# A change to a kernel

A Trainium2 kernel in raw Bass. Each change is traced through the code before it is run; then its result is given, and at the end why.

## The inputs

From the reference program:

~~~python
kernel_name = 'mk_seq_preln_d1_jaxref_r4_e9fa6a'
~~~

The reference program's inputs, by name, type and shape:

~~~text
L0_attn_x: float32 [2, 2048, 256]
L0_attn_Wq: float32 [256, 256]
L0_attn_bq: float32 [256]
L0_attn_Wk: float32 [256, 256]
L0_attn_bk: float32 [256]
L0_attn_Wv: float32 [256, 256]
L0_attn_bv: float32 [256]
L0_attn_Wo: float32 [256, 256]
L0_attn_bo: float32 [256]
L0_ffn_rW1: float32 [256, 512]
L0_ffn_rb1: float32 [512]
L0_ffn_rW2: float32 [512, 4]
L0_ffn_rb2: float32 [4]
L0_ffn_We1: float32 [4, 256, 1024]
L0_ffn_be1: float32 [4, 1024]
L0_ffn_We2: float32 [4, 1024, 256]
L0_ffn_be2: float32 [4, 256]
~~~

## The kernel

This version passes the check below. Parts that the changes do not touch are left out, as marked.

~~~python
from contextlib import ExitStack
import numpy as np
import concourse.bass as bass
from concourse import mybir
F32 = mybir.dt.float32
F32R = mybir.dt.float32r
BF16 = mybir.dt.bfloat16
ALU = mybir.AluOpType
ACT = mybir.ActivationFunctionType
AXIS = mybir.AxisListType
P = 128
BATCH, SEQ, DIM = 2, 2048, 256
HEADS = 16
HD = DIM // HEADS
TOKENS = BATCH * SEQ
TILES = TOKENS // P
BT = 4
BLOCK = BT * P
BLOCKS = TOKENS // BLOCK
BPS = SEQ // BLOCK
ST = SEQ // P
KD = DIM // P
NHEADS = BATCH * HEADS
EXPERTS, HIDDEN, RHID = 4, 1024, 512
MH = HIDDEN // P
MR = RHID // P
JUMP, LOCAL_STRENGTH, WINDOW, EPS = 0.6, 0.4, 3, 1e-10
LN_EPS = 1e-5
PIECES = 3
PIECE_RUNS = (3, 2, 1)
STACK = HD * sum(PIECE_RUNS)
SROWS = STACK + PIECES
WIN = P + 2 * WINDOW
BAND = BT * WIN + 2 * WINDOW
LOOK = 20
SHIFT_AT = 13
QUAD = 32
GATE_STEPS = 13
def ds(start, size):
    return bass.ds(start, size)
def twice(engine, pairs, body):
    with engine.Fori(0, pairs - 1) as i:
        body(i, False)
    body(pairs - 1, True)
def wait_apart(engine, count, sem, value, held, held_value):
    if isinstance(value, int):
        engine.wait_ge(sem, value)
    else:
        engine.reg_mov(count, value)
        engine.wait_ge(held, held_value)
        engine.wait_ge(sem, count)
def project(nc, ctx, dram, keep):
    def sb(name, shape, dt=F32):
        return ctx.enter_context(nc.sbuf_tensor(name, shape, dt))
    def sem(name):
        return ctx.enter_context(nc.semaphore(name))
    x_sb, v_sb, ident = keep["x"], keep["v"], keep["ident"]
# ... lines 58 to 70 left out
    psum = ctx.enter_context(nc.psum_tensor("psum_project", [P, 8, BLOCK], F32))
# ... lines 72 to 92 left out
    CONSTS = 9
    block = ctx.enter_context(nc.Block())
    @block.sync
    def _(sp):
        for dst, src in (
            (ident[:], dram["ident"]), (keep["jump"][:], dram["jump"]),
            (w["q"][:], dram["wqT"].rearrange("(k p) n -> p k n", p=P)),
            (w["k"][:], dram["wkT"].rearrange("(k p) n -> p k n", p=P)),
            (w["v"][:], dram["wvT"].rearrange("(k p) n -> p k n", p=P)),
            (bias_qk[:, 0, :], dram["bq"]),
            (bias_qk[:, 1, :], dram["bk"]),
            (bias_v[:], dram["bv"].rearrange("(o f) -> o f", o=1).partition_broadcast(P)),
            (bias_o[:], dram["bo"].rearrange("(o f) -> o f", o=1).partition_broadcast(P)),
        ):
            sp.dma_start(dst, src).then_inc(const_in, 16)
        with sp.Fori(0, pairs) as i:
            for u in range(2):
                t = (2 * i + u) * BT
                sp.wait_ge(x_in[u], 16 * i)
                sp.dma_start(x_sb[:, ds(t, BT), :],
                             dram["x"].rearrange("(n p) f -> p n f", p=P)[:, ds(t, BT), :]).then_inc(x_in[u], 16)
        with sp.Fori(0, pairs) as i:
            for u in range(2):
                blk = 2 * i + u
                for qk in range(2):
                    for m in range(KD):
                        sp.wait_ge(piece3[m], 2 * blk + qk + 1)
                        head = (blk // BPS) * HEADS + m * (HEADS // KD)
                        for c in range(PIECES):
                            dst = dram["qk_pieces"][qk, ds(head, HEADS // KD), c, :, ds((blk % BPS) * BLOCK, BLOCK)]
                            sp.dma_start(dst, pieces[u][:, qk, c, m, :]).then_inc(stored[u], 16)
        for u in range(2):
            sp.wait_ge(stored[u], 16 * 2 * KD * PIECES * pairs)
    @block.gpsimd
    def _(pool):
        nc.gpsimd.memset(half[:], -0.5).then_inc(const_set, 1)
        nc.gpsimd.memset(v_sb[:, :, 0, :], 0.0).then_inc(const_set, 1)
        nc.gpsimd.memset(v_sb[:, :, ST + 1, :], 0.0).then_inc(const_set, 1)
        pool.wait_ge(const_set, 3)
        def rstds(i, last):
            for u in range(2):
                pool.wait_ge(var_ready[u], i + 1)
                nc.gpsimd.tensor_tensor(rstd[u][:], var[u][:], half[:], ALU.pow).then_inc(rstd_ready[u], 1)
        with pool.Fori(0, pairs) as i:
            rstds(i, False)
        pool.wait_ge(const_in, 16 * CONSTS)
        for u in range(2):
            pool.wait_ge(xn_ready[u], pairs)
        nc.gpsimd.tensor_tensor(x_sb[:], x_sb[:], bias_o[:].unsqueeze(1).broadcast_to([P, TILES, DIM]),
                                ALU.add).then_inc(const_set, 1)
    @block.vector
    def _(dve):
        STEPS = 2
        count = dve.alloc_register("project_count")
# ... lines 147 to 159 left out
        def normalise(i, u):
            blk = 2 * i + u
            dve.wait_ge(rstd_ready[u], i + 1)
            dve.wait_ge(t_ready[u], i)
            for t in range(BT):
                last = nc.vector.tensor_scalar(xn[u][:, t, :], x_sb[:, ds(blk * BT + t, 1), :].squeeze(1),
                                               mv[u][:, t, 0:1], rstd[u][:, t:t + 1], ALU.subtract, ALU.mult)
            last.then_inc(xn_ready[u], 1)
# ... lines 168 to 194 left out
        def body(i, last):
            norm(i, 1)
            normalise(i, 1)
            evacuate(i, 0)
            if not last:
                norm(i + 1, 0)
                normalise(i + 1, 0)
            evacuate(i, 1)
        twice(dve, pairs, body)
    @block.scalar
    def _(act):
        act.wait_ge(const_in, 16 * CONSTS)
        def copy_T(i, u):
            act.wait_ge(t_ready[u], i + 1)
            nc.scalar.activation(xnT[u][:], ps_t[u], ACT.Copy).then_inc(xnT_ready[u], 1)
        def first_pieces(i, u):
            blk = 2 * i + u
            act.wait_ge(stored[u], 16 * 2 * KD * PIECES * i)
            for qk in range(2):
                for m in range(KD):
                    act.wait_ge(qk_ready[m], 2 * blk + qk + 1)
                    nc.scalar.activation(pieces[u][:, qk, 0, m, :], ps_qk[m], ACT.Identity,
                                         bias=bias_qk[:, qk, m:m + 1]).then_inc(piece1[m], 1)
        copy_T(0, 0)
        def body(i, last):
            copy_T(i, 1)
            first_pieces(i, 0)
            if not last:
                copy_T(i + 1, 0)
            first_pieces(i, 1)
        twice(act, pairs, body)
    @block.tensor
    def _(pe):
        pe.wait_ge(const_in, 16 * CONSTS)
        def transposes(i, u):
            pe.wait_ge(xn_ready[u], i + 1)
            pe.wait_ge(xnT_ready[u], i)
            for k in range(KD):
                for t in range(BT):
                    last = nc.tensor.transpose(ps_t[u][:, k, t * P:(t + 1) * P],
                                               xn[u][:, t, k * P:(k + 1) * P], ident[:])
            last.then_inc(t_ready[u], 1)
        def products(i, u):
            blk = 2 * i + u
            pe.wait_ge(xnT_ready[u], i + 1)
            for vb in range(2):
                pe.wait_ge(v_read[vb], blk)
                for t in range(2):
                    for k in range(KD):
                        last = nc.tensor.matmul(ps_v[vb][:, t * DIM:(t + 1) * DIM],
                                                xnT[u][:, k, (2 * vb + t) * P:(2 * vb + t + 1) * P],
                                                w["v"][:, k, :], start=k == 0, stop=k == KD - 1)
                last.then_inc(v_ready[vb], 1)
            for qk in range(2):
                for m in range(KD):
                    pe.wait_ge(qk_read[m], 2 * blk + qk)
                    for k in range(KD):
                        last = nc.tensor.matmul(ps_qk[m], w["qk"[qk]][:, k, m * P:(m + 1) * P], xnT[u][:, k, :],
                                                start=k == 0, stop=k == KD - 1)
                    last.then_inc(qk_ready[m], 1)
        transposes(0, 0)
        def body(i, last):
            transposes(i, 1)
            products(i, 0)
            if not last:
                transposes(i + 1, 0)
            products(i, 1)
        twice(pe, pairs, body)
def attend(nc, ctx, dram, keep):
    def sb(name, shape, dt=F32):
        return ctx.enter_context(nc.sbuf_tensor(name, shape, dt))
    def sem(name):
        return ctx.enter_context(nc.semaphore(name))
    v_sb, o_sb, ident, ident16 = keep["v"], keep["o"], keep["ident"], keep["ident16"]
    max_q = [sb(f"max_q{u}", [STACK, SEQ], BF16) for u in range(2)]
    max_k = [sb(f"max_k{u}", [STACK, SEQ], BF16) for u in range(2)]
    score_q = [sb(f"score_q{u}", [SROWS, SEQ], BF16) for u in range(2)]
    score_k = [sb(f"score_k{u}", [SROWS, SEQ], BF16) for u in range(2)]
    v_ones = [sb(f"v_ones{u}", [P, ST, QUAD]) for u in range(2)]
    probs = [sb(f"probs{c}", [P, SEQ]) for c in range(2)]
    heads_sb = sb("heads_sb", [P, BLOCK])
    part_max = sb("part_max", [P, ST, BPS])
    neg_max = sb("neg_max", [P, ST])
    shift = sb("shift", [P, PIECES, ST], BF16)
    shift_rest = sb("shift_rest", [P, ST])
    shift_row = sb("shift_row", [PIECES * ST, P], BF16)
    inv_sum = sb("inv_sum", [P, ST])
    psum = ctx.enter_context(nc.psum_tensor("psum_attend", [P, 8, BLOCK], F32))
    ps_s = [psum[:, 0:2, :], psum[:, 2:4, :]]
    ps_m = [psum[:, 4, :], psum[:, 5, :]]
    ps_o = psum[:, 6, :]
    ps_tr = psum[:, 7, :]
    ps_shift = ps_tr[0:PIECES * ST, 0:P // 2].bitcast(BF16)
    ones_set = sem("ones_set")
    max_in = [sem(f"max_in{u}") for u in range(2)]
    score_in = [sem(f"score_in{u}") for u in range(2)]
    shift_in = [sem(f"shift_in{u}") for u in range(2)]
    v_in = [sem(f"v_in{u}") for u in range(2)]
    m_ready = [sem(f"m_ready{c}") for c in range(2)]
    m_read = [sem(f"m_read{c}") for c in range(2)]
    shift_step, shift_ready = sem("shift_step"), sem("shift_ready")
    shift_tr, shift_copied = sem("shift_tr"), sem("shift_copied")
    s_ready = [sem(f"s_ready{c}") for c in range(2)]
    exp_done = [sem(f"exp_done{c}") for c in range(2)]
    pv_done = [sem(f"pv_done{c}") for c in range(2)]
    o_copied, o_tr, o_inv, o_read = sem("o_copied"), sem("o_tr"), sem("o_inv"), sem("o_read")
    pairs = NHEADS // 2
    LOADS = 2 * len(PIECE_RUNS)
    block = ctx.enter_context(nc.Block())
    @block.sync
    def _(sp):
        def load(q_stack, k_stack, n, signal):
            row = 0
            for j, run in enumerate(PIECE_RUNS):
                span = slice(row, row + run * HD)
                sp.dma_start(q_stack[span, :], dram["qk_pieces"][0, ds(n, 1), 0:run, :, :].squeeze(0)
                             ).then_inc(signal, 16)
                sp.dma_start(k_stack[span, :], dram["qk_pieces"][1, ds(n, 1), j:j + 1, :, :].squeeze(0)
                             .broadcast_to([run, HD, SEQ])).then_inc(signal, 16)
                row += run * HD
        def load_shift(m, u):
            sp.wait_ge(shift_copied, m + 1)
            for c in range(PIECES):
                sp.dma_start(score_q[u][STACK + c:STACK + c + 1, :].rearrange("o (t q) -> o t q", q=P),
                             shift_row[c * ST:(c + 1) * ST, :]).then_inc(shift_in[u], 16)
        load(max_q[0], max_k[0], 0, max_in[0])
        load(max_q[1], max_k[1], 1, max_in[1])
        load(score_q[0], score_k[0], 0, score_in[0])
        load(score_q[1], score_k[1], 1, score_in[1])
        load_shift(0, 0)
        def body(i, last):
            for u in range(2):
                n = 2 * i + u
                if not last:
                    sp.wait_ge(m_ready[1], 2 * ST * (n + 1))
                    load(max_q[u], max_k[u], n + 2, max_in[u])
                if not (last and u):
                    load_shift(n + 1, 1 - u)
                if not last:
                    sp.wait_ge(s_ready[1], ST * (n + 1))
                    load(score_q[u], score_k[u], n + 2, score_in[u])
        twice(sp, pairs, body)
    @block.gpsimd
    def _(pool):
        for u in range(2):
            nc.gpsimd.memset(v_ones[u][:], 1.0).then_inc(ones_set, 1)
            pool.wait_ge(ones_set, 2 * u + 1)
            nc.gpsimd.memset(score_k[u][STACK:SROWS, :], 1.0).then_inc(ones_set, 1)
            pool.wait_ge(ones_set, 2 * u + 2)
        nc.gpsimd.tensor_copy(ident16[:], ident[:]).then_inc(ones_set, 1)
        pool.wait_ge(ones_set, 5)
        def stage(n, u):
            nc.gpsimd.tensor_copy(v_ones[u][:, :, 0:HD], v_sb[:, ds(n, 1), 1:ST + 1, :].squeeze(1)
                                  ).then_inc(v_in[u], 1)
        stage(0, 0)
        pool.wait_ge(v_in[0], 1)
        stage(1, 1)
        with pool.Fori(0, pairs - 1) as i:
            for u in range(2):
                n = 2 * i + u
                pool.wait_ge(pv_done[1], ST // 2 * (n + 1))
                pool.wait_ge(v_in[1 - u], i + 1 + u)
                stage(n + 2, u)
    @block.vector
    def _(dve):
        SHIFT_STEPS = 5
        def maxima(g, t):
            for c in range(BPS):
                dve.wait_ge(m_ready[c % 2], 2 * g + c // 2 + 1)
                nc.vector.tensor_reduce(part_max[:, t, c:c + 1], ps_m[c % 2], axis=AXIS.X, op=ALU.max
                                        ).then_inc(m_read[c % 2], 1)
        def split_shift(m):
            for c in range(2):
                dve.wait_ge(m_read[c], 2 * ST * (m + 1))
            base = SHIFT_STEPS * m
            nc.vector.tensor_reduce(neg_max[:], part_max[:], axis=AXIS.X, op=ALU.max, negate=True
                                    ).then_inc(shift_step, 1)
            dve.wait_ge(shift_step, base + 1)
            dve.wait_ge(shift_tr, m)
            nc.vector.tensor_copy(shift[:, 0, :], neg_max[:]).then_inc(shift_step, 1)
            dve.wait_ge(shift_step, base + 2)
            nc.vector.tensor_tensor(shift_rest[:], neg_max[:], shift[:, 0, :], ALU.subtract).then_inc(shift_step, 1)
            dve.wait_ge(shift_step, base + 3)
            nc.vector.tensor_copy(shift[:, 1, :], shift_rest[:]).then_inc(shift_step, 1)
            dve.wait_ge(shift_step, base + 4)
            nc.vector.tensor_tensor(neg_max[:], shift_rest[:], shift[:, 1, :], ALU.subtract).then_inc(shift_step, 1)
            dve.wait_ge(shift_step, base + 5)
            nc.vector.tensor_copy(shift[:, 2, :], neg_max[:]).then_inc(shift_ready, 1)
        def normalise(n):
            tr = ps_tr.rearrange("p (c b e) -> p c b e", c=BT, b=BPS)
            dve.wait_ge(o_tr, n + 1)
            nc.vector.reciprocal(inv_sum[:].rearrange("p (c b) -> p c b", c=BT), tr[:, :, :, HD]
                                 ).then_inc(o_inv, 1)
            dve.wait_ge(o_inv, n + 1)
            out = o_sb[:, ds(n, 1), :, :].squeeze(1).rearrange("p (b c) d -> p c b d", c=BT)
            nc.vector.tensor_tensor(out, tr[:, :, :, 0:HD],
                                    inv_sum[:].rearrange("p (c b) -> p c b", c=BT).unsqueeze(3)
                                    .broadcast_to([P, BT, BPS, HD]), ALU.mult).then_inc(o_read, 1)
        for t in range(ST):
            maxima(t, t)
        split_shift(0)
        for t in range(LOOK - ST):
            maxima(ST + t, t)
        def body(i, last):
            for u in range(2):
                n = 2 * i + u
                for kb in range(ST):
                    ahead = kb + LOOK - ST
                    if not (last and u + ahead // ST > 0):
                        maxima(ST * (n + 1) + ahead, ahead % ST)
                    if ahead == ST - 1 and not (last and u):
                        split_shift(n + 1)
                normalise(n)
        twice(dve, pairs, body)
    @block.scalar
    def _(act):
        def exp(n, kb, c):
            g = ST * n + kb
            act.wait_ge(s_ready[c], g + 1)
            if c == 0:
                act.wait_ge(pv_done[kb % 2], ST // 2 * n + kb // 2)
            nc.scalar.activation(probs[kb % 2][:, c * 2 * BLOCK:(c + 1) * 2 * BLOCK], ps_s[c], ACT.Exp,
                                 scale=float(HD) ** -0.5).then_inc(exp_done[c], 1)
        def copy_shift(m):
            act.wait_ge(shift_tr, m + 1)
            nc.scalar.activation(shift_row[:], ps_shift, ACT.Copy).then_inc(shift_copied, 1)
        copy_shift(0)
        exp(0, 0, 0)
        def body(i, last):
            for u in range(2):
                n = 2 * i + u
                exp(n, 0, 1)
                for kb in range(1, ST):
                    exp(n, kb, 0)
                    if kb == SHIFT_AT and not (last and u):
                        act.wait_ge(shift_in[u], 16 * PIECES * (i + 1))
                        copy_shift(n + 1)
                    exp(n, kb, 1)
                if not (last and u):
                    exp(n + 1, 0, 0)
                act.wait_ge(pv_done[1], ST // 2 * (n + 1))
                act.wait_ge(o_tr, n)
                nc.scalar.activation(heads_sb[:], ps_o, ACT.Copy).then_inc(o_copied, 1)
        twice(act, pairs, body)
    @block.tensor
    def _(pe):
        def maxima(g, t, u, cs):
            for c in cs:
                pe.wait_ge(m_read[c % 2], 2 * g + c // 2)
                last = nc.tensor.matmul(ps_m[c % 2], max_q[u][:, t * P:(t + 1) * P],
                                        max_k[u][:, c * BLOCK:(c + 1) * BLOCK], start=True, stop=True)
                last.then_inc(m_ready[c % 2], 1)
        def scores(g, kb, u, c):
            pe.wait_ge(exp_done[c], g)
            for j in range(2):
                last = nc.tensor.matmul(ps_s[c][:, j, :], score_k[u][:, kb * P:(kb + 1) * P],
                                        score_q[u][:, (2 * c + j) * BLOCK:(2 * c + j + 1) * BLOCK],
                                        start=True, stop=True)
            last.then_inc(s_ready[c], 1)
        def values(n, kb, u):
            pe.wait_ge(exp_done[1], ST * n + kb + 1)
            if kb == 0:
                pe.wait_ge(o_copied, n)
            for j in range(BPS):
                last = nc.tensor.matmul(ps_o[QUAD * j:QUAD * (j + 1), :], v_ones[u][:, kb, :],
                                        probs[kb % 2][:, j * BLOCK:(j + 1) * BLOCK],
                                        start=kb == 0, stop=kb == ST - 1)
            last.then_inc(pv_done[kb % 2], 1)
        count = pe.alloc_register("attend_count")
        def transpose_shift(m):
            if not isinstance(m, int) or m > 0:
                pe.wait_ge(o_read, m - 1)
            wait_apart(pe, count, shift_ready, m + 1, ones_set, 5)
            nc.tensor.transpose(ps_shift, shift[:].rearrange("p c t -> p (c t)"), ident16[:]).then_inc(shift_tr, 1)
        pe.wait_ge(ones_set, 5)
        pe.wait_ge(max_in[0], 16 * LOADS)
        for t in range(ST):
            maxima(t, t, 0, range(BPS))
        pe.wait_ge(max_in[1], 16 * LOADS)
        for t in range(LOOK - ST):
            maxima(ST + t, t, 1, range(BPS))
            if t == 0:
                transpose_shift(0)
        pe.wait_ge(score_in[0], 16 * LOADS)
        pe.wait_ge(shift_in[0], 16 * PIECES)
        for c in range(2):
            scores(0, 0, 0, c)
        def body(i, last):
            for u in range(2):
                n = 2 * i + u
                pe.wait_ge(v_in[u], i + 1)
                for kb in range(ST):
                    ahead = kb + LOOK - ST
                    mu = (u + 1 + ahead // ST) % 2
                    ahead_of_end = last and u + ahead // ST > 0
                    no_next = last and u == 1 and kb == ST - 1
                    if ahead == ST and not ahead_of_end:
                        pe.wait_ge(max_in[mu], 16 * LOADS * (i + 2))
                    if kb == SHIFT_AT and not (last and u):
                        transpose_shift(n + 1)
                    if kb == ST - 1 and not no_next:
                        pe.wait_ge(score_in[1 - u], 16 * LOADS * (i + 1 + u))
                        pe.wait_ge(shift_in[1 - u], 16 * PIECES * (i + 1 + u))
                    for c in range(2):
                        if c == 1 and kb == ST - 1:
                            values(n, kb, u)
                        if not no_next:
                            scores(ST * n + kb + 1, (kb + 1) % ST, u if kb < ST - 1 else 1 - u, c)
                        if not ahead_of_end:
                            maxima(ST * (n + 1) + ahead, ahead % ST, mu, range(2 * c, 2 * c + 2))
                    if kb < ST - 1:
                        values(n, kb, u)
                pe.wait_ge(o_copied, n + 1)
                pe.wait_ge(o_read, n)
                pe.wait_ge(shift_copied, n + (1 if last and u else 2))
                for c in range(BT):
                    last_mm = nc.tensor.transpose(ps_tr[:, c * P:(c + 1) * P], heads_sb[:, c * P:(c + 1) * P],
                                                  ident[:])
                last_mm.then_inc(o_tr, 1)
        twice(pe, pairs, body)
def route(nc, ctx, dram, keep):
    def sb(name, shape, dt=F32):
        return ctx.enter_context(nc.sbuf_tensor(name, shape, dt))
    def sem(name):
        return ctx.enter_context(nc.semaphore(name))
    x_sb, v_sb, o_sb, ident, jump = (keep[n] for n in ("x", "v", "o", "ident", "jump"))
# ... lines 521 to 528 left out
    o_st = sb("o_st", [P, BT, DIM])
# ... lines 530 to 540 left out
    psum = ctx.enter_context(nc.psum_tensor("psum_route", [P, 8, BLOCK], F32))
# ... lines 542 to 556 left out
    CONSTS = 4
    block = ctx.enter_context(nc.Block())
    def steps(engine, first, second):
        first(0)
        with engine.Fori(0, BLOCKS - 1) as i:
            first(i + 1)
            second(i)
        second(BLOCKS - 1)
    @block.sync
    def _(sp):
        for dst, src in ((w_r1, dram["rW1"].rearrange("(k p) n -> p k n", p=P)),
                         (w_o[:], dram["woT"].rearrange("(k p) n -> p k n", p=P)),
                         (w_r2[:], dram["rW2"].rearrange("(k p) n -> p k n", p=P)),
                         (b_r1[:], dram["rb1"])):
            sp.dma_start(dst, src).then_inc(const_in, 16)
        with sp.Fori(0, BLOCKS) as i:
            sp.wait_ge(a_ready[KD - 1], i)
            sp.dma_start(band[:], dram["band"][ds(i % BPS, 1)].squeeze(0)).then_inc(band_in, 16)
    @block.gpsimd
    def _(pool):
        nc.gpsimd.memset(half[:], -0.5).then_inc(half_set, 1)
        pool.wait_ge(half_set, 1)
        with pool.Fori(0, BLOCKS) as i:
            pool.wait_ge(var_ready, i + 1)
            nc.gpsimd.tensor_tensor(rstd[:], var[:], half[:], ALU.pow).then_inc(rstd_ready, 1)
    @block.scalar
    def _(act):
        def stage(i):
            heads, kt = (i // BPS) * HEADS, (i % BPS) * BT
            act.wait_ge(a_ready[KD - 1], i)
            def tiles(src, at, n):
                return src[:, ds(heads, HEADS), ds(at, n), :].rearrange("p h t d -> p t h d")
            def to(dst):
                return dst[:].rearrange("p t (h d) -> p t h d", d=HD)
            nc.scalar.activation(to(o_st), tiles(o_sb, kt, BT), ACT.Copy)
            nc.scalar.activation(to(v_st), tiles(v_sb, kt + 1, BT), ACT.Copy)
            for p0, p1, at in ((0, 64, kt + BT + 1), (64, 96, kt + BT + 1), (96, P, kt)):
                last = nc.scalar.activation(v_halo[p0:p1, :].rearrange("p (h d) -> p h d", d=HD),
                                            v_sb[p0:p1, ds(heads, HEADS), ds(at, 1), :].squeeze(2), ACT.Copy)
            last.then_inc(staged, 1)
        def first(i):
            for m in range(KD):
                act.wait_ge(a_ready[m], i + 1)
                if m == 0:
                    act.wait_ge(o_ready, i)
                nc.scalar.activation(attnT[:, m, :], ps_a[m], ACT.Copy).then_inc(a_copied[m], 1)
        def second(i):
            act.wait_ge(t_ready, i + 1)
            nc.scalar.activation(xT_hi[:, :, ds(i * BLOCK, BLOCK)], ps_t, ACT.Copy).then_inc(hi_ready, 1)
            for m in range(MR):
                act.wait_ge(r_ready[m], i + 1)
                nc.scalar.activation(rh[:, m, :], ps_r[m % 2], ACT.Gelu, bias=b_r1[:, m:m + 1]
                                     ).then_inc(rh_ready[m], 1)
            act.wait_ge(lg_ready, i + 1)
            nc.scalar.activation(logitsT[:], ps_r[0], ACT.Copy).then_inc(lg_copied, 1)
        act.wait_ge(const_in, 16 * CONSTS)
        nc.scalar.activation(w_r1_hi[:], w_r1, ACT.Copy).then_inc(w_hi, 1)
        act.wait_ge(w_lo, 1)
        stage(0)
        first(0)
        with act.Fori(0, BLOCKS - 1) as i:
            stage(i + 1)
            first(i + 1)
            second(i)
        second(BLOCKS - 1)
    @block.vector
    def _(dve):
        count = dve.alloc_register("route_count")
        dve.wait_ge(w_hi, 1)
        nc.vector.tensor_tensor(w_r1_lo[:], w_r1, w_r1_hi[:].bitcast(F32), ALU.subtract).then_inc(w_lo, 1)
        def first(i):
            tiles = ds(i * BT, BT)
            dve.wait_ge(o_ready, i + 1)
            nc.vector.tensor_tensor(x_sb[:, tiles, :].rearrange("p t f -> p (t f)"),
                                    ps_w.rearrange("p b f -> p (b f)"),
                                    x_sb[:, tiles, :].rearrange("p t f -> p (t f)"), ALU.add).then_inc(residual, 1)
            wait_apart(dve, count, residual, i + 1, w_lo, 1)
            for t in range(BT):
                last = nc.vector.bn_stats(stats[:, t, :], x_sb[:, ds(i * BT + t, 1), :].squeeze(1))
            last.then_inc(stat_step, 1)
            wait_apart(dve, count, stat_step, 2 * i + 1, w_lo, 1)
            for t in range(BT):
                last = nc.vector.bn_aggr(mv[:, t, :], stats[:, t, :])
            last.then_inc(stat_step, 1)
            dve.wait_ge(stat_step, 2 * i + 2)
            nc.vector.tensor_scalar_add(var[:], mv[:, :, 1], LN_EPS).then_inc(var_ready, 1)
            dve.wait_ge(rstd_ready, i + 1)
            dve.wait_ge(t_ready, i)
            for t in range(BT):
                last = nc.vector.tensor_scalar(xn[:, t, :], x_sb[:, ds(i * BT + t, 1), :].squeeze(1),
                                               mv[:, t, 0:1], rstd[:, t:t + 1], ALU.subtract, ALU.mult)
            last.then_inc(xn_ready, 1)
        def second(i):
            cols = ds(i * BLOCK, BLOCK)
            dve.wait_ge(hi_ready, i + 1)
            nc.vector.tensor_tensor(xT_lo[:, :, cols], ps_t, xT_hi[:, :, cols].bitcast(F32), ALU.subtract
                                    ).then_inc(lo_ready, 1)
            dve.wait_ge(lg_tr, i + 1)
            nc.vector.tensor_reduce(logits[:, ds(i * BT, BT), :],
                                    ps_r[1].rearrange("p (c j e) -> p c e j", c=BT, j=MR)[:, :, 0:EXPERTS, :],
                                    axis=AXIS.X, op=ALU.add).then_inc(lg_read, 1)
        first(0)
        with dve.Fori(0, BLOCKS - 1) as i:
            first(i + 1)
            second(i)
        second(BLOCKS - 1)
# ... lines 663 to 727 left out
def experts(nc, ctx, dram, keep):
    def sb(name, shape, dt=F32):
        return ctx.enter_context(nc.sbuf_tensor(name, shape, dt))
    def sem(name):
        return ctx.enter_context(nc.semaphore(name))
# ... lines 733 to 740 left out
    before = sb("before", [P, 2, EXPERTS, EXPERTS])
# ... lines 742 to 744 left out
    NT = [P, TILES]
# ... lines 746 to 751 left out
    psum = ctx.enter_context(nc.psum_tensor("psum_experts", [P, 8, BLOCK], F32))
# ... lines 753 to 765 left out
    CONSTS = 4
    block = ctx.enter_context(nc.Block())
    @block.sync
    def _(sp):
        for e in range(EXPERTS):
            sp.wait_ge(lo_set, 2 * e)
            sp.dma_start(raw1[:], dram["We1"][e].rearrange("(k p) n -> p k n", p=P)).then_inc(raw_in, 16)
            sp.dma_start(raw2[:], dram["We2"][e].rearrange("(k p) n -> p k n", p=P)).then_inc(raw_in, 16)
            if e == 0:
                for dst, src in ((b1[:], dram["be1"]), (b2[:], dram["be2"].rearrange("(o e) f -> o e f", o=1)
                                                        .partition_broadcast(P)),
                                 (b_r2[:], dram["rb2"].rearrange("(o e) -> o e", o=1).partition_broadcast(P)),
                                 (before[:], dram["before"].rearrange("(o c) e j -> o c e j", o=1)
                                  .partition_broadcast(P))):
                    sp.dma_start(dst, src).then_inc(const_in, 16)
        with sp.Fori(0, BLOCKS) as i:
            sp.wait_ge(acc_done, (EXPERTS - 1) * BLOCKS + i + 1)
            sp.dma_start(dram["out"].rearrange("(n p) f -> p n f", p=P)[:, ds(i * BT, BT), :],
                         x_sb[:, ds(i * BT, BT), :]).then_inc(out_stored, 16)
        sp.wait_ge(out_stored, 16 * BLOCKS)
    @block.gpsimd
    def _(pool):
        for e in range(1, EXPERTS):
            pool.wait_ge(raw_in, 32 * (e + 1))
            if e >= 2:
                pool.wait_ge(h_used[3], 2 * BLOCKS * (e - 1))
            for n, (raw, w) in enumerate(((raw1, w1), (raw2, w2))):
                nc.gpsimd.tensor_copy(w[e % 2][0][:], raw[:]).then_inc(hi_set, 1)
                pool.wait_ge(hi_set, 2 * e + n + 1)
                nc.gpsimd.tensor_tensor(w[e % 2][1][:], raw[:], w[e % 2][0][:].bitcast(F32), ALU.subtract
                                        ).then_inc(lo_set, 1)
                pool.wait_ge(lo_set, 2 * e + n + 1)
    @block.scalar
    def _(act):
        act.wait_ge(shifted, 1)
        nc.scalar.activation(prob[:], prob[:], ACT.Exp).then_inc(exp_ready, 1)
        act.wait_ge(raw_in, 32)
        for n, (raw, w) in enumerate(((raw1, w1), (raw2, w2))):
            nc.scalar.activation(w[0][0][:], raw[:], ACT.Copy).then_inc(hi_set, 1)
        act.wait_ge(const_in, 16 * CONSTS)
        act.wait_ge(gate_step, GATE_STEPS)
        for e in range(EXPERTS):
            with act.Fori(0, BLOCKS) as b:
                n = e * BLOCKS + b
                for m in range(MH):
                    act.wait_ge(h_ready[m % 2], MH // 2 * n + m // 2 + 1)
                    act.wait_ge(h_lo_ready[m % 2], MH // 2 * n + m // 2)
                    nc.scalar.activation(h[m % 2][:], ps_h[m % 2], ACT.Gelu, bias=b1[:, e, m:m + 1]
                                         ).then_inc(gelu_done[m % 2], 1)
    @block.vector
    def _(dve):
        done = [0]
        def gate_op(instruction):
            instruction.then_inc(gate_step, 1)
            done[0] += 1
            dve.wait_ge(gate_step, done[0])
# ... lines 822 to 854 left out
        def accumulate(e, b):
            n = e * BLOCKS + b
            dve.wait_ge(acc_done, n)
            for t in range(BT):
# ... lines 859 to 861 left out
                else:
                    dve.wait_ge(h_used[3], 2 * (n + 1))
                nc.vector.scalar_tensor_tensor(acc, ps_y[t], g, acc, ALU.mult, ALU.add).then_inc(y_read[t], 1)
            for t in range(BT):
                acc, g = x_sb[:, ds(b * BT + t, 1), :].squeeze(1), gate[:, ds(b * BT + t, 1), e]
# ... lines 867 to 871 left out
            def body(b, last):
                n = e * BLOCKS + b
                for m in range(1, MH):
                    halves(n, m)
                if not (last and e == EXPERTS - 1):
                    halves(n + 1, 0)
                accumulate(e, b)
# ... lines 879 to 911 left out
            def body(b, last):
                for m in range(MH):
                    if m < MH - 1:
                        hidden(e, b, m + 1)
                    elif not last:
                        hidden(e, b + 1, 0)
                    elif e < EXPERTS - 1:
                        pe.wait_ge(lo_set, 2 * (e + 2))
                        hidden(e + 1, 0, 0)
                    output(e, b, m)
            twice(pe, BLOCKS, body)
def program(nc, dram):
    with ExitStack() as whole:
        def sb(name, shape, dt=F32):
            return whole.enter_context(nc.sbuf_tensor(name, shape, dt))
        keep = {
            "x": sb("x_sb", [P, TILES, DIM]), "ident": sb("ident_sb", [P, P]), "jump": sb("jump_sb", [P, P]),
            "ident16": sb("ident16", [P, P], BF16), "logits": sb("logits", [P, TILES, EXPERTS]),
        }
        dram["qk_pieces"] = nc.dram_tensor("qk_pieces", (2, NHEADS, PIECES, HD, SEQ), BF16, kind="Internal").ap()
        with ExitStack() as tokens:
            for n, tiles in (("v", ST + 2), ("o", ST)):
                keep[n] = tokens.enter_context(nc.sbuf_tensor(f"{n}_sb", [P, NHEADS, tiles, HD], F32))
            for stage in (project, attend):
                with ExitStack() as ctx:
                    stage(nc, ctx, dram, keep)
            for n in ("xT_hi", "xT_lo"):
                keep[n] = whole.enter_context(nc.sbuf_tensor(n, [P, KD, TOKENS], F32R, side="right"))
# ... lines 940 to 961 left out
def kernel(**inputs):
# ... lines 963 to 970 left out
    def columns(v):
        return v.reshape(-1, P).T
# ... lines 973 to 983 left out
    dram = {n: nc.dram_tensor(f"in_{n}", v.shape, mybir.dt.from_np(v.dtype), kind="ExternalInput").ap()
            for n, v in arrays.items()}
    dram["out"] = nc.dram_tensor("out", (TOKENS, DIM), F32, kind="ExternalOutput").ap()
# ... lines 987 to 990 left out
~~~

## The check

Each version is built for the chip and then run in the instruction-level simulator with its race detector on. The run must end, and the outputs must be finite and agree with the reference within bounds. A version can fail by a data race, a semaphore race, a deadlock, NaN or inf, wrong values, a read of memory that it has not written, or a refusal by the build. The simulator fills memory that was never written with NaN and refuses most reads of bytes that still belong to an earlier tile. The race detector takes semaphore waits and drains, with what follows from them, as order. Queue order serves between TensorE's matmuls and transposes, except in the row-tile case below; on another engine it does not order a compute instruction's write after an earlier compute instruction's read, whatever the distance. It also counts as data races, when nothing orders them, two engines on one PSUM bank and 32-partition quadrant, reads included; two matmuls from different row tiles of one tiling mode into one bank and quadrant; and two Pool instructions in which different Q7 cores both read or both write the same 16 partitions, the cores being counted from each operand's start partition. A wait on an engine's compute instruction covers its earlier compute instructions. Most reads of SBUF or PSUM bytes last written under another tensor's name are refused, padding included.

## Change 1, to the kernel above

~~~diff
--- before.py
+++ after.py
@@ -273,33 +273,38 @@
     v_ones = [sb(f"v_ones{u}", [P, ST, QUAD]) for u in range(2)]
     probs = [sb(f"probs{c}", [P, SEQ]) for c in range(2)]
     heads_sb = sb("heads_sb", [P, BLOCK])
-    part_max = sb("part_max", [P, ST, BPS])
+    heads_tok = sb("heads_tok", [P, BLOCK])
+    part_max = sb("part_max", [P, ST, 2])
     neg_max = sb("neg_max", [P, ST])
     shift = sb("shift", [P, PIECES, ST], BF16)
     shift_rest = sb("shift_rest", [P, ST])
     shift_row = sb("shift_row", [PIECES * ST, P], BF16)
     inv_sum = sb("inv_sum", [P, ST])
     psum = ctx.enter_context(nc.psum_tensor("psum_attend", [P, 8, BLOCK], F32))
-    ps_s = [psum[:, 0:2, :], psum[:, 2:4, :]]
-    ps_m = [psum[:, 4, :], psum[:, 5, :]]
-    ps_o = psum[:, 6, :]
+    ps_s = [psum[:, c, :] for c in range(3)]
+    ps_o = psum[:, 3, :]
+    ps_m = [psum[:, 4:6, :], psum[:, 6:8, :]]
     ps_tr = psum[:, 7, :]
     ps_shift = ps_tr[0:PIECES * ST, 0:P // 2].bitcast(BF16)
+    CH = BPS
     ones_set = sem("ones_set")
     max_in = [sem(f"max_in{u}") for u in range(2)]
     score_in = [sem(f"score_in{u}") for u in range(2)]
     shift_in = [sem(f"shift_in{u}") for u in range(2)]
-    v_in = [sem(f"v_in{u}") for u in range(2)]
-    m_ready = [sem(f"m_ready{c}") for c in range(2)]
-    m_read = [sem(f"m_read{c}") for c in range(2)]
+    v_in = sem("v_in")
+    m_ready, m_read = sem("m_ready"), sem("m_read")
     shift_step, shift_ready = sem("shift_step"), sem("shift_ready")
     shift_tr, shift_copied = sem("shift_tr"), sem("shift_copied")
-    s_ready = [sem(f"s_ready{c}") for c in range(2)]
-    exp_done = [sem(f"exp_done{c}") for c in range(2)]
-    pv_done = [sem(f"pv_done{c}") for c in range(2)]
-    o_copied, o_tr, o_inv, o_read = sem("o_copied"), sem("o_tr"), sem("o_inv"), sem("o_read")
+    s_ready, exp_done = sem("s_ready"), sem("exp_done")
+    pv_done = sem("pv_done")
+    o_copied = sem("o_copied")
+    o_tr, tok_copied = sem("o_tr"), sem("tok_copied")
+    inv_ready = sem("inv_ready")
+    tok_used = sem("tok_used")
     pairs = NHEADS // 2
     LOADS = 2 * len(PIECE_RUNS)
+    PV_OPEN = 2
+    POOL_SET = 6
     block = ctx.enter_context(nc.Block())
     @block.sync
     def _(sp):
@@ -318,20 +323,20 @@
                 sp.dma_start(score_q[u][STACK + c:STACK + c + 1, :].rearrange("o (t q) -> o t q", q=P),
                              shift_row[c * ST:(c + 1) * ST, :]).then_inc(shift_in[u], 16)
         load(max_q[0], max_k[0], 0, max_in[0])
+        load(score_q[0], score_k[0], 0, score_in[0])
         load(max_q[1], max_k[1], 1, max_in[1])
-        load(score_q[0], score_k[0], 0, score_in[0])
         load(score_q[1], score_k[1], 1, score_in[1])
         load_shift(0, 0)
         def body(i, last):
             for u in range(2):
                 n = 2 * i + u
                 if not last:
-                    sp.wait_ge(m_ready[1], 2 * ST * (n + 1))
+                    sp.wait_ge(m_ready, 2 * ST * (n + 1))
                     load(max_q[u], max_k[u], n + 2, max_in[u])
                 if not (last and u):
                     load_shift(n + 1, 1 - u)
                 if not last:
-                    sp.wait_ge(s_ready[1], ST * (n + 1))
+                    sp.wait_ge(s_ready, CH * ST * (n + 1))
                     load(score_q[u], score_k[u], n + 2, score_in[u])
         twice(sp, pairs, body)
     @block.gpsimd
@@ -343,34 +348,35 @@
             pool.wait_ge(ones_set, 2 * u + 2)
         nc.gpsimd.tensor_copy(ident16[:], ident[:]).then_inc(ones_set, 1)
         pool.wait_ge(ones_set, 5)
+        nc.gpsimd.memset(heads_sb[:], 1.0).then_inc(o_copied, 1)
+        pool.wait_ge(o_copied, 1)
         def stage(n, u):
             nc.gpsimd.tensor_copy(v_ones[u][:, :, 0:HD], v_sb[:, ds(n, 1), 1:ST + 1, :].squeeze(1)
-                                  ).then_inc(v_in[u], 1)
+                                  ).then_inc(v_in, 1)
         stage(0, 0)
-        pool.wait_ge(v_in[0], 1)
+        pool.wait_ge(v_in, 1)
         stage(1, 1)
         with pool.Fori(0, pairs - 1) as i:
             for u in range(2):
                 n = 2 * i + u
-                pool.wait_ge(pv_done[1], ST // 2 * (n + 1))
-                pool.wait_ge(v_in[1 - u], i + 1 + u)
+                pool.wait_ge(pv_done, ST * (n + 1) + PV_OPEN)
+                pool.wait_ge(v_in, n + 2)
                 stage(n + 2, u)
     @block.vector
     def _(dve):
-        SHIFT_STEPS = 5
         def maxima(g, t):
-            for c in range(BPS):
-                dve.wait_ge(m_ready[c % 2], 2 * g + c // 2 + 1)
-                nc.vector.tensor_reduce(part_max[:, t, c:c + 1], ps_m[c % 2], axis=AXIS.X, op=ALU.max
-                                        ).then_inc(m_read[c % 2], 1)
+            for p in range(2):
+                dve.wait_ge(m_ready, 2 * g + p + 1)
+                nc.vector.tensor_reduce(part_max[:, t, p:p + 1], ps_m[p].rearrange("q b f -> q (b f)"),
+                                        axis=AXIS.X, op=ALU.max).then_inc(m_read, 1)
         def split_shift(m):
-            for c in range(2):
-                dve.wait_ge(m_read[c], 2 * ST * (m + 1))
-            base = SHIFT_STEPS * m
+            dve.wait_ge(m_read, 2 * ST * (m + 1))
+            base = 5 * m
             nc.vector.tensor_reduce(neg_max[:], part_max[:], axis=AXIS.X, op=ALU.max, negate=True
                                     ).then_inc(shift_step, 1)
             dve.wait_ge(shift_step, base + 1)
-            dve.wait_ge(shift_tr, m)
+            if not isinstance(m, int) or m > 0:
+                dve.wait_ge(shift_tr, m)
             nc.vector.tensor_copy(shift[:, 0, :], neg_max[:]).then_inc(shift_step, 1)
             dve.wait_ge(shift_step, base + 2)
             nc.vector.tensor_tensor(shift_rest[:], neg_max[:], shift[:, 0, :], ALU.subtract).then_inc(shift_step, 1)
@@ -381,15 +387,14 @@
             dve.wait_ge(shift_step, base + 5)
             nc.vector.tensor_copy(shift[:, 2, :], neg_max[:]).then_inc(shift_ready, 1)
         def normalise(n):
-            tr = ps_tr.rearrange("p (c b e) -> p c b e", c=BT, b=BPS)
-            dve.wait_ge(o_tr, n + 1)
-            nc.vector.reciprocal(inv_sum[:].rearrange("p (c b) -> p c b", c=BT), tr[:, :, :, HD]
-                                 ).then_inc(o_inv, 1)
-            dve.wait_ge(o_inv, n + 1)
+            tok = heads_tok[:].rearrange("p (c b e) -> p c b e", c=BT, b=BPS)
+            inv = inv_sum[:].rearrange("p (c b) -> p c b", c=BT)
+            dve.wait_ge(tok_copied, n + 1)
+            nc.vector.reciprocal(inv, tok[:, :, :, HD]).then_inc(inv_ready, 1)
+            dve.wait_ge(inv_ready, n + 1)
             out = o_sb[:, ds(n, 1), :, :].squeeze(1).rearrange("p (b c) d -> p c b d", c=BT)
-            nc.vector.tensor_tensor(out, tr[:, :, :, 0:HD],
-                                    inv_sum[:].rearrange("p (c b) -> p c b", c=BT).unsqueeze(3)
-                                    .broadcast_to([P, BT, BPS, HD]), ALU.mult).then_inc(o_read, 1)
+            nc.vector.tensor_tensor(out, tok[:, :, :, 0:HD], inv.unsqueeze(3).broadcast_to([P, BT, BPS, HD]),
+                                    ALU.mult).then_inc(tok_used, 1)
         for t in range(ST):
             maxima(t, t)
         split_shift(0)
@@ -402,116 +407,144 @@
                     ahead = kb + LOOK - ST
                     if not (last and u + ahead // ST > 0):
                         maxima(ST * (n + 1) + ahead, ahead % ST)
+                    if kb == 1:
+                        normalise(n)
                     if ahead == ST - 1 and not (last and u):
                         split_shift(n + 1)
-                normalise(n)
         twice(dve, pairs, body)
+        normalise(NHEADS)
     @block.scalar
     def _(act):
+        act.sem_inc(pv_done, PV_OPEN)
+        act.sem_inc(tok_used, 1)
         def exp(n, kb, c):
-            g = ST * n + kb
-            act.wait_ge(s_ready[c], g + 1)
+            j = CH * kb + c
+            act.wait_ge(s_ready, CH * ST * n + j + 1)
             if c == 0:
-                act.wait_ge(pv_done[kb % 2], ST // 2 * n + kb // 2)
-            nc.scalar.activation(probs[kb % 2][:, c * 2 * BLOCK:(c + 1) * 2 * BLOCK], ps_s[c], ACT.Exp,
-                                 scale=float(HD) ** -0.5).then_inc(exp_done[c], 1)
+                act.wait_ge(pv_done, ST * n + kb - 1 + PV_OPEN)
+            nc.scalar.activation(probs[kb % 2][:, c * BLOCK:(c + 1) * BLOCK], ps_s[j % 3], ACT.Exp,
+                                 scale=float(HD) ** -0.5).then_inc(exp_done, 1)
         def copy_shift(m):
             act.wait_ge(shift_tr, m + 1)
             nc.scalar.activation(shift_row[:], ps_shift, ACT.Copy).then_inc(shift_copied, 1)
+        def copy_tok(n):
+            act.wait_ge(tok_used, n + 1)
+            act.wait_ge(o_tr, n + 1)
+            nc.scalar.activation(heads_tok[:], ps_tr, ACT.Copy).then_inc(tok_copied, 1)
         copy_shift(0)
-        exp(0, 0, 0)
+        for c in range(CH):
+            exp(0, 0, c)
         def body(i, last):
             for u in range(2):
                 n = 2 * i + u
-                exp(n, 0, 1)
                 for kb in range(1, ST):
                     exp(n, kb, 0)
-                    if kb == SHIFT_AT and not (last and u):
+                    if kb == 1:
+                        copy_tok(n)
+                    if kb == SHIFT_AT + 1 and not (last and u):
                         act.wait_ge(shift_in[u], 16 * PIECES * (i + 1))
                         copy_shift(n + 1)
-                    exp(n, kb, 1)
+                    for c in range(1, CH):
+                        exp(n, kb, c)
                 if not (last and u):
-                    exp(n + 1, 0, 0)
-                act.wait_ge(pv_done[1], ST // 2 * (n + 1))
-                act.wait_ge(o_tr, n)
+                    for c in range(CH):
+                        exp(n + 1, 0, c)
+                act.wait_ge(o_tr, n + 1)
+                act.wait_ge(pv_done, ST * (n + 1) + PV_OPEN)
                 nc.scalar.activation(heads_sb[:], ps_o, ACT.Copy).then_inc(o_copied, 1)
         twice(act, pairs, body)
+        copy_tok(NHEADS)
     @block.tensor
     def _(pe):
-        def maxima(g, t, u, cs):
-            for c in cs:
-                pe.wait_ge(m_read[c % 2], 2 * g + c // 2)
-                last = nc.tensor.matmul(ps_m[c % 2], max_q[u][:, t * P:(t + 1) * P],
+        count = pe.alloc_register("attend_count")
+        def maxima(g, t, u, p):
+            if not isinstance(g, int) or g > 0:
+                pe.wait_ge(m_read, 2 * g + p - 1)
+            for j in range(2):
+                c = 2 * p + j
+                last = nc.tensor.matmul(ps_m[p][:, j, :], max_q[u][:, t * P:(t + 1) * P],
                                         max_k[u][:, c * BLOCK:(c + 1) * BLOCK], start=True, stop=True)
-                last.then_inc(m_ready[c % 2], 1)
-        def scores(g, kb, u, c):
-            pe.wait_ge(exp_done[c], g)
-            for j in range(2):
-                last = nc.tensor.matmul(ps_s[c][:, j, :], score_k[u][:, kb * P:(kb + 1) * P],
-                                        score_q[u][:, (2 * c + j) * BLOCK:(2 * c + j + 1) * BLOCK],
-                                        start=True, stop=True)
-            last.then_inc(s_ready[c], 1)
+            last.then_inc(m_ready, 1)
+        def scores(n, kb, u, c):
+            j = CH * kb + c
+            g = CH * ST * n + j
+            used = g if j == 0 else g - 2
+            if not isinstance(used, int) or used > 0:
+                pe.wait_ge(exp_done, used)
+            nc.tensor.matmul(ps_s[j % 3], score_k[u][:, kb * P:(kb + 1) * P],
+                             score_q[u][:, c * BLOCK:(c + 1) * BLOCK], start=True, stop=True).then_inc(s_ready, 1)
         def values(n, kb, u):
-            pe.wait_ge(exp_done[1], ST * n + kb + 1)
+            pe.wait_ge(exp_done, CH * (ST * n + kb + 1))
             if kb == 0:
-                pe.wait_ge(o_copied, n)
+                pe.wait_ge(o_copied, n + 1)
             for j in range(BPS):
                 last = nc.tensor.matmul(ps_o[QUAD * j:QUAD * (j + 1), :], v_ones[u][:, kb, :],
                                         probs[kb % 2][:, j * BLOCK:(j + 1) * BLOCK],
                                         start=kb == 0, stop=kb == ST - 1)
-            last.then_inc(pv_done[kb % 2], 1)
-        count = pe.alloc_register("attend_count")
+            last.then_inc(pv_done, 1)
         def transpose_shift(m):
-            if not isinstance(m, int) or m > 0:
-                pe.wait_ge(o_read, m - 1)
-            wait_apart(pe, count, shift_ready, m + 1, ones_set, 5)
+            wait_apart(pe, count, shift_ready, m + 1, ones_set, POOL_SET - 1)
             nc.tensor.transpose(ps_shift, shift[:].rearrange("p c t -> p (c t)"), ident16[:]).then_inc(shift_tr, 1)
-        pe.wait_ge(ones_set, 5)
+        def transpose_heads(n):
+            pe.wait_ge(o_copied, n + 1)
+            for c in range(BT):
+                last = nc.tensor.transpose(ps_tr[:, c * P:(c + 1) * P], heads_sb[:, c * P:(c + 1) * P], ident[:])
+            last.then_inc(o_tr, 1)
+        pe.wait_ge(ones_set, POOL_SET - 1)
         pe.wait_ge(max_in[0], 16 * LOADS)
         for t in range(ST):
-            maxima(t, t, 0, range(BPS))
+            for p in range(2):
+                maxima(t, t, 0, p)
         pe.wait_ge(max_in[1], 16 * LOADS)
         for t in range(LOOK - ST):
-            maxima(ST + t, t, 1, range(BPS))
-            if t == 0:
-                transpose_shift(0)
+            for p in range(2):
+                if (t, p) == (1, 1):
+                    pe.wait_ge(m_read, 2 * (ST + 1))
+                    transpose_shift(0)
+                    pe.wait_ge(shift_copied, 1)
+                maxima(ST + t, t, 1, p)
         pe.wait_ge(score_in[0], 16 * LOADS)
         pe.wait_ge(shift_in[0], 16 * PIECES)
-        for c in range(2):
+        for c in range(CH):
             scores(0, 0, 0, c)
         def body(i, last):
             for u in range(2):
                 n = 2 * i + u
-                pe.wait_ge(v_in[u], i + 1)
+                pe.wait_ge(v_in, n + 1)
                 for kb in range(ST):
                     ahead = kb + LOOK - ST
-                    mu = (u + 1 + ahead // ST) % 2
-                    ahead_of_end = last and u + ahead // ST > 0
-                    no_next = last and u == 1 and kb == ST - 1
-                    if ahead == ST and not ahead_of_end:
+                    g, mu = ST * (n + 1) + ahead, (u + 1 + ahead // ST) % 2
+                    more_maxima = not (last and u + ahead // ST > 0)
+                    more_scores = not (last and u == 1 and kb == ST - 1)
+                    nxt = (n, kb + 1, u) if kb < ST - 1 else (n + 1, 0, 1 - u)
+                    if ahead == ST and more_maxima:
                         pe.wait_ge(max_in[mu], 16 * LOADS * (i + 2))
-                    if kb == SHIFT_AT and not (last and u):
-                        transpose_shift(n + 1)
-                    if kb == ST - 1 and not no_next:
+                    if kb == ST - 1 and more_scores:
                         pe.wait_ge(score_in[1 - u], 16 * LOADS * (i + 1 + u))
                         pe.wait_ge(shift_in[1 - u], 16 * PIECES * (i + 1 + u))
-                    for c in range(2):
-                        if c == 1 and kb == ST - 1:
-                            values(n, kb, u)
-                        if not no_next:
-                            scores(ST * n + kb + 1, (kb + 1) % ST, u if kb < ST - 1 else 1 - u, c)
-                        if not ahead_of_end:
-                            maxima(ST * (n + 1) + ahead, ahead % ST, mu, range(2 * c, 2 * c + 2))
-                    if kb < ST - 1:
-                        values(n, kb, u)
-                pe.wait_ge(o_copied, n + 1)
-                pe.wait_ge(o_read, n)
-                pe.wait_ge(shift_copied, n + (1 if last and u else 2))
-                for c in range(BT):
-                    last_mm = nc.tensor.transpose(ps_tr[:, c * P:(c + 1) * P], heads_sb[:, c * P:(c + 1) * P],
-                                                  ident[:])
-                last_mm.then_inc(o_tr, 1)
+                    if more_scores:
+                        scores(*nxt, 0)
+                    if more_maxima:
+                        maxima(g, ahead % ST, mu, 0)
+                    if kb == 0:
+                        pe.wait_ge(m_read, 2 * g if more_maxima else 2 * ST * NHEADS)
+                        transpose_heads(n)
+                    if kb == SHIFT_AT and not (last and u):
+                        pe.wait_ge(m_read, 2 * g if more_maxima else 2 * ST * NHEADS)
+                        transpose_shift(n + 1)
+                    if more_scores:
+                        for c in range(1, CH):
+                            scores(*nxt, c)
+                    if more_maxima:
+                        if kb == 0:
+                            pe.wait_ge(tok_copied, n + 1)
+                        if kb == SHIFT_AT:
+                            pe.wait_ge(shift_copied, n + 2)
+                        maxima(g, ahead % ST, mu, 1)
+                    values(n, kb, u)
         twice(pe, pairs, body)
+        pe.wait_ge(tok_copied, NHEADS)
+        transpose_heads(NHEADS)
 def route(nc, ctx, dram, keep):
     def sb(name, shape, dt=F32):
         return ctx.enter_context(nc.sbuf_tensor(name, shape, dt))
@@ -588,7 +621,7 @@
                 return src[:, ds(heads, HEADS), ds(at, n), :].rearrange("p h t d -> p t h d")
             def to(dst):
                 return dst[:].rearrange("p t (h d) -> p t h d", d=HD)
-            nc.scalar.activation(to(o_st), tiles(o_sb, kt, BT), ACT.Copy)
+            nc.scalar.activation(to(o_st), tiles(o_sb[:, 1:NHEADS + 1], kt, BT), ACT.Copy)
             nc.scalar.activation(to(v_st), tiles(v_sb, kt + 1, BT), ACT.Copy)
             for p0, p1, at in ((0, 64, kt + BT + 1), (64, 96, kt + BT + 1), (96, P, kt)):
                 last = nc.scalar.activation(v_halo[p0:p1, :].rearrange("p (h d) -> p h d", d=HD),
@@ -930,8 +963,8 @@
         }
         dram["qk_pieces"] = nc.dram_tensor("qk_pieces", (2, NHEADS, PIECES, HD, SEQ), BF16, kind="Internal").ap()
         with ExitStack() as tokens:
-            for n, tiles in (("v", ST + 2), ("o", ST)):
-                keep[n] = tokens.enter_context(nc.sbuf_tensor(f"{n}_sb", [P, NHEADS, tiles, HD], F32))
+            keep["v"] = tokens.enter_context(nc.sbuf_tensor("v_sb", [P, NHEADS, ST + 2, HD], F32))
+            keep["o"] = tokens.enter_context(nc.sbuf_tensor("o_sb", [P, NHEADS + 1, ST, HD], F32))
             for stage in (project, attend):
                 with ExitStack() as ctx:
                     stage(nc, ctx, dram, keep)
~~~

### Trace

1. The hunks in order.
- Allocations: `heads_tok` (2048 B) is new and `part_max` becomes [P, ST, 2]. `ps_s` is banks 0-2, `ps_o` is 3, `ps_m` is 4-5 and 6-7, and `ps_tr`/`ps_shift` stay in 7, inside `ps_m[1]`. Paired semaphores merge; `tok_copied`, `inv_ready` and `tok_used` are new.
- SP: initial loads are reordered and waits use the merged counts.
- Pool: `heads_sb` memset to 1.0, and waits carry `PV_OPEN`.
- DVE: two-bank reduces; `normalise` reads `heads_tok` at kb 1, with an extra call at the end.
- ACT: two `sem_inc`, exps of 512 columns, `copy_tok`.
- PE: three-bank scores, paired maxima, `transpose_heads(n)` at kb 0.
- Route reads `o_sb[:, 1:NHEADS + 1]`, and `o_sb` has 33 slots.

2. Space in attend. `x_sb` 32768, small keeps 1792, `v_sb` 36864, `o_sb` 33792, stacks 32768, `v_ones` 4096, `probs` 16384, the two heads buffers 4096, and small tiles under 2 KiB. That is about 163 KiB, well inside 208. Route grows by 1024 B; its allocations are partly left out, so no total can be formed.

3. Can a score overwrite an unread bank? Within a head, j needs exp j-3, a count of g-2, which `used` gives. At a head boundary j=63 is bank 0 and the next j=0 is also bank 0; `used = g` covers it. For the next j=1, bank 1 was last j=61 and the count 64n-1 covers up to j=62. For j=2, bank 2 was j=62 and the count 64n covers it. At n=0, c=0,1,2 have used at most 0 and skip; c=3 waits 1. No overwrite.

4. Probabilities. `exp(n, kb, 0)` waits `ST * n + kb - 1 + PV_OPEN`. With the initial 2, that means 16n+kb-1 value groups, through kb-2. (0,0) waits 1, (0,1) waits 2, (0,2) waits 3, hence values(0,0). For (n,0) the last reader of probs[0] is (n-1,14), covered by 16n-1. `values` waits `CH * (ST * n + kb + 1)`, all four chunks. The two-slot rotation is held by these counts.

5. Can the mixed incrementers race?
- `pv_done`: ACT adds 2 before its first exp, and PE's first increment follows `exp_done >= 4`, so the two are ordered. Pool's 16(n+1)+2 then means all of head n.
- `tok_used`: ACT adds 1; DVE's first increment follows `tok_copied` 1, after that.
- `o_copied`: Pool gives 1. ACT's first increment follows `o_tr >= 1`, which follows PE's wait for `o_copied >= 1`, so no increment can stand in for another.
- `v_in`: only Pool increments it, each after a wait on the one before.

6. Bank 7, the riskiest sharing. `maxima(g, ., p)` waits `2 * g + p - 1`; for p=1 that is 2g reads, including (g-1,1). For n=0, kb=0, g=20: maxima p=0 writes banks 4-5, PE waits `m_read` 40, then `transpose_heads(0)` writes bank 7. DVE has by then read everything in banks 6-7. ACT reads after `o_tr` 1, and PE waits `tok_copied` 1 before `maxima(g, ..., 1)`. At kb=13, g=33, PE waits 66, transposes the shift and waits `shift_copied` 2 before p=1. The prologue at (1,1) waits 34, transposes, waits `shift_copied` 1, then issues g=17 p=1. Middle heads repeat this with larger g.

7. The last pair has no maxima to carry the closing waits. n=30, kb=13: `m_read` 1024 = 2·16·32, shift 31 is transposed, and no direct `shift_copied` wait follows. Does `transpose_heads(31)` collide with ACT's copy? At kb=15 PE waits `shift_in[1]` 48·16, fed by DMAs that SP issued after `shift_copied` 32. That closes the gap. Head 31 kb=0 waits 1024 again; the final transpose waits `tok_copied` 32. ACT's final copy waits `o_tr` 33 and `tok_used` 33 = 1+32.

8. Deadlock at kb=0. PE issues scores(n,1,0) before waiting for heads. ACT first finishes the head n-1 copy, which needs values(n-1,15) and `o_tr` n, both already issued, then exp(n,1,0), then `copy_tok(n)`. PE's later scores(n,1,3) needs only exp(n,1,0), which precedes the copy. `copy_tok(n)` needs `normalise(n-1)`, placed at DVE's kb 1 of the previous head. DVE's kb 0 and 1 maxima for head n depend on this copy, while `normalise(n-1)` does not depend on them. No cycle.

9. Deadlock at the shift. DVE splits at kb=11 and PE transposes at 13 after scores(14,0). ACT copies after exp(n,14,0), which needs values through 12. PE scores(14,3) needs exp(14,0) only. With the old `SHIFT_AT` on ACT, exp(13,0) would also have worked; the new place is consistent with PE. At kb=15, scores(n+1,0,0) wants all 64 exps of head n; exp(15,·) needs values(13). It progresses.

10. SP. Load n+2 into the max buffers waits `m_ready` 32(n+1), which is all of head n. Load into score waits `s_ready` 64(n+1). `load_shift(n+1, 1-u)` follows the earlier wait 64n, so rows 96-98 are free. `shift_row` is rewritten only after `shift_in[u]` 48(i+1). At kb=12 PE needs max load n+2, whose SP wait was already satisfiable.

11. Same-engine write after read on DVE. `inv_sum` is rewritten after `tok_copied` n+1, which follows `tok_used` n+1, thus the previous multiply. `neg_max` is rewritten after `m_read` 32(m+1), from reduces later than the last copy that read it; a wait on those covers it. The next `part_max` writes come after `shift_step` base+1. `shift[0]` is rewritten after `shift_tr` m, and skipping it at m=0 loses nothing.

12. `heads_sb` on ACT: written after `o_tr` n+1, when `transpose_heads(n)` has read it. `ps_o` is read after pv 16(n+1)+2, and values(n+1,0) waits `o_copied` n+2. Both directions are held.

13. Values. `heads_sb` is 1.0 for n=0, so slot 0 receives 1·(1/1), finite and never used. Head h is transposed in call h+1 and lands in slot h+1, up to 32 of 33. Route's slice starts at 1, so head h is read back correctly. Row QUAD·j+16 still holds the sum. Two-bank maxima cover chunks 2p and 2p+1, all four in total.

14. Legality. Pool touches SBUF only; ACT and DVE read PSUM as fp32, or as bf16 at an aligned start, which the Trainium skill's PSUM page permits. Each matmul output is at most one bank. The reduce spans two adjacent banks of 512. `act.sem_inc` with an amount of 2 and counts up to 2048 remain unseen builder behaviour.

15. No fault was found. The riskiest access is `transpose_heads` into bank 7, shared with DVE's reduce and ACT's copies; `pe.wait_ge(m_read, 2 * g ...)` before it and `pe.wait_ge(tok_copied, n + 1)` after it close it. The remaining doubt is the pre-increment of `pv_done` and route's unseen space total. The forecast is a pass.

Verdict before the run: it passes the check (chance of passing: 83 in 100).

### Result

The version passed the check.

## Why change 1 passed

A near version deadlocked:

~~~text
DeadlockException: Deadlock detected!
simulate(): machine quiescent with 13 timeline(s) still parked — deadlock:
  The program has branches, so an instruction said to be still to come may never run.
  Core 0: PE is stuck at I-4424 (EventSemaphore, just before kernel.py:491): m_read (Sem142) is 1024 and must be >= 1032. Everything found on this core that adds to it has run; DVE I-1774 (TensorReduce, kernel.py:370) is the last in program order.
  Core 0: SP is stuck at I-4645 (EventSemaphore, just before kernel.py:603): barrier_Pool_Activation_PE_DVE_SP_release (Sem97) is 0 and must be >= 1. PL I-4648 (EventSemaphore, just before kernel.py:609) 
~~~

From that version to this one:

~~~diff
--- before.py
+++ after.py
@@ -528,5 +528,5 @@
                         maxima(g, ahead % ST, mu, 0)
                     if kb == 0:
-                        pe.wait_ge(m_read, 2 * g)
+                        pe.wait_ge(m_read, 2 * g if more_maxima else 2 * ST * NHEADS)
                         transpose_heads(n)
                     if kb == SHIFT_AT and not (last and u):
@@ -544,4 +544,5 @@
                     values(n, kb, u)
         twice(pe, pairs, body)
+        pe.wait_ge(tok_copied, NHEADS)
         transpose_heads(NHEADS)
 def route(nc, ctx, dram, keep):
~~~

Bank 7 is both `ps_tr` and part of `ps_m[1]`. PE therefore has to wait for DVE's reduces before a transpose writes there, and the easiest place to break this is the end of the maxima stream. Only 2·16·32 = 1024 reduces ever increment `m_read`. In head 31 at kb 0, `ahead` is 4, so g = 16·32 + 4 = 516, and `more_maxima` is false.

The near version waited `2 * g` = 1032. Its message says exactly that: `m_read` is 1024 and must be >= 1032, with DVE I-1774 (TensorReduce) as the last adder in program order. The passing line, `pe.wait_ge(m_read, 2 * g if more_maxima else 2 * ST * NHEADS)`, waits 1024, which is reachable and covers every reduce. With maxima left, 2g covers every reduce before tile g, and `pe.wait_ge(tok_copied, n + 1)` holds the next write to banks 6-7 until ACT has copied.

The deciding rule comes from the code and the message: a wait must not exceed the increments ever issued. That PSUM must be guarded by bank and quadrant is the Trainium skill's PSUM rule.

On a chip. No chip run of this version is shown, and a pass in the simulator leaves that open.

The trace in hindsight. The forecast was right. Step 7 decided it: head 31 at kb 0 waits 1024, the full count of reduces. Three statements are false. Step 2: "about 163 KiB"; the listed tiles and small ones make 163232 B, about 159.4 KiB. Step 7: "The last pair has no maxima"; head 30 still issues them for kb 0 to 11. Step 9: "exp(13,0) would also have worked"; scores(n,14,0) waits 64n+54, which needs exp(n,13,1), so an ACT copy placed between exp(n,13,0) and exp(n,13,1) would deadlock with PE (not run). The pass settles step 14's doubt about `act.sem_inc` with amount 2 and step 2's about route's space; both rested on unprinted behaviour or lines.

To carry over. When a loop that runs ahead of its consumer is cut off at the end, compare each wait computed from the look-ahead index with the total number of increments ever issued, in the last trips where the look-ahead work is skipped.
